# A change to a kernel

A Trainium2 kernel in raw Bass. Each change is traced through the code before it is run; then its result is given, and at the end why.

## The inputs

From the reference program:

~~~python
kernel_name = 'mk_adaln_d1_jaxref_r4_8b40f5'
~~~

The reference program's inputs, by name, type and shape:

~~~text
L0_attn_x: float32 [4, 1024, 256]
L0_attn_Wq: float32 [256, 256]
L0_attn_bq: float32 [256]
L0_attn_Wk: float32 [256, 256]
L0_attn_bk: float32 [256]
L0_attn_Wv: float32 [256, 256]
L0_attn_bv: float32 [256]
L0_ffn_gate_w: float32 [256, 8]
L0_ffn_dense_1_w: float32 [8, 1024, 256]
L0_ffn_dense_1_b: float32 [8, 1024]
L0_ffn_dense_2_w: float32 [8, 256, 512]
L0_ffn_dense_2_b: float32 [8, 256]
L0_c: float32 [4, 256]
L0_wmod: float32 [256, 1536]
~~~

## The kernel

This version passes the check below. Parts that the changes do not touch are left out, as marked.

~~~python
import math
from contextlib import ExitStack
import numpy as np
import concourse.bass as bass
from concourse import mybir
ALU = mybir.AluOpType
ACT = mybir.ActivationFunctionType
F32 = mybir.dt.float32
BF16 = mybir.dt.bfloat16
FP16 = mybir.dt.float16
I32 = mybir.dt.int32
U32 = mybir.dt.uint32
AX_X = mybir.AxisListType.X
P = 128
BATCH, SEQ, D = 4, 1024, 256
TOKENS = BATCH * SEQ
KD = D // P
EXPERTS, HID = 8, 512
KF = HID // P
TOP_K = 2
BLK = 512
NBLK = TOKENS // BLK
TPB = BLK // P
TILES = TOKENS // P
PAIRS = TOKENS * TOP_K
PCOLS = PAIRS // P
SUB = 2
MT = SUB * P
MOE_TILES = PAIRS // MT + EXPERTS - 1
SLOT_COLS = SUB * MOE_TILES
ROW = 2 * D + 4
OUT_ROWS = TOKENS + SUB * P
# ... lines 33 to 57 left out
def adaln_moe_kernel(nc, x, wqkv, bqkv, gate_w, w1, b1, w2, b2, c_t, wmod, dft, idft, ident, tri, iota, ramp, out):
    place, order = psum_plan()
    ROT = 4
    h_scratch = nc.dram_tensor("h_scratch", (TOKENS, ROW), I32).ap()
    mod_tab = nc.dram_tensor("mod_tab", (BATCH, 4, D), I32).ap()
    x_blk = x.rearrange("(t j p) d -> t p j d", p=P, j=TPB)
    out_blk = out[0:TOKENS, :].rearrange("(t j p) d -> t p j d", p=P, j=TPB)
# ... lines 65 to 67 left out
    with ExitStack() as ctx:
        def sb(name, shape, dt=F32):
            return ctx.enter_context(nc.sbuf_tensor(name, shape, dt))
        def sem(name):
            return ctx.enter_context(nc.semaphore(name))
        def sems(name, n):
            return [sem(f"{name}{i}") for i in range(n)]
        w1_sb = sb("w1_sb", [P, 2, EXPERTS * KD * 2 * HID], FP16)
        w_stage = sb("w_stage", [P, 2, WCH])
        ident_sb = sb("ident_sb", [P, P])
        ident_h = sb("ident_h", [P, P], FP16)
        ident_sw = sb("ident_sw", [P, P])
        ident_neg = sb("ident_neg", [P, P], FP16)
        gb_bc = sb("gb_bc", [P, 2, D])
        gates = sb("gates", [P, TILES, EXPERTS])
        best = sb("best", [P, TILES, 8])
        best_i = sb("best_i", [P, TILES, 8], U32)
        iota_all = sb("iota_all", [P, P + 1])
        iota_sb = iota_all[:, 0:P]
# ... lines 87 to 91 left out
        def carve(n):
            cursor[0] += n
            assert cursor[0] <= REGION, cursor
            return region[:, cursor[0] - n:cursor[0]]
# ... lines 96 to 113 left out
        h2_parts = carve(TPB * D).bitcast(FP16).rearrange("p (j a d) -> p j a d", j=TPB, a=2)
        h2_rows = h2_parts.rearrange("p j a d -> p (j a d)").bitcast(I32).rearrange("p (j d) -> p j d", j=TPB)
        mod_bc = carve(BATCH * 3 * D).rearrange("p (b m d) -> p b m d", b=BATCH, m=3)
        NF = 2 * P + 1
# ... lines 118 to 120 left out
        gate_h = carve(KD * EXPERTS).bitcast(FP16).rearrange("p (a k e) -> p a k e", a=2, k=KD)
# ... lines 122 to 149 left out
        w2_sb = carve(EXPERTS * KF * D).bitcast(FP16).rearrange("p (a n) -> p a n", a=2)
        xg_raw = carve(XG * SUB * ROW)
        xg = xg_raw.bitcast(FP16).rearrange("p (s u d) -> p s u d", s=XG, u=SUB)
        xg_rows = xg_raw.bitcast(I32).rearrange("p (s u d) -> p s u d", s=XG, u=SUB)
        xg_t = carve(2 * SUB * D).bitcast(FP16).rearrange("p (s c n) -> p s c n", s=2, c=2 * KD)
        gs = carve(SUB * HID).rearrange("p (f n) -> p f n", f=KF)
        vv = carve(2 * SUB * HID).rearrange("p (s f n) -> p s f n", s=2, f=KF)
        hid = carve(2 * SUB * HID).bitcast(FP16).rearrange("p (s a f n) -> p s a f n", s=2, a=2, f=KF)
        b1_t = carve(EXPERTS * 2 * KF).rearrange("p (e a q) -> p e a q", e=EXPERTS, a=2)
        b2_bc = carve(EXPERTS * D)
        y_sb = w_stage[:, 1, 0:2 * SUB * D].rearrange("p (s u d) -> p s u d", s=2, u=SUB)
        gather_idx = carve(SLOT_COLS).bitcast(I32)
        scatter_idx = carve(SLOT_COLS).bitcast(I32)
        te_word = carve(SIX + 1).bitcast(I32)
        second = carve(SLOT_COLS)
        pw_now = carve(2 * SUB).rearrange("p (s u) -> p s u", s=2)
        te_cmp = carve(TE * EXPERTS).rearrange("p (i e) -> p i e", e=EXPERTS)
        perm = carve(3 * SLOT_COLS).rearrange("p (a i) -> p a i", a=3)
        tile_e = carve(TE)
        words = carve(SIX + 1)
        spare = carve(SUB)
        pw_tmp = carve(2 * TILES).rearrange("p (a t) -> p a t", a=2)
        pw_row = carve(4 * TILES).rearrange("p (t a) -> p t a", a=4)
# ... lines 173 to 179 stand in the diff
        ramp_i = ramp_sb[:, 0:P * PCOLS].rearrange("p (i c) -> p i c", c=PCOLS)
        ramp_c = ramp_sb[:, P * PCOLS:]
        C1 = 2 * TPB * (NBLK - 2)
        C2 = PCOLS - C1
        picked = carve(EXPERTS * (C1 + 2) // 2).bitcast(BF16)[:, 0:EXPERTS * (C1 + 1)].rearrange("p (e c) -> p e c", e=EXPERTS)
        keep = carve(EXPERTS * (C1 + 2) // 2).bitcast(BF16)[:, 0:EXPERTS * (C1 + 1)].rearrange("p (e c) -> p e c", e=EXPERTS)
        ahead = carve(EXPERTS * (C1 + 2) // 2).bitcast(BF16)[:, 0:EXPERTS * (C1 + 1)].rearrange("p (e c) -> p e c", e=EXPERTS)
        picked2 = carve(EXPERTS * (C2 + 2) // 2).bitcast(BF16)[:, 0:EXPERTS * (C2 + 1)].rearrange("p (e c) -> p e c", e=EXPERTS)
        keep2 = carve(EXPERTS * (C2 + 2) // 2).bitcast(BF16)[:, 0:EXPERTS * (C2 + 1)].rearrange("p (e c) -> p e c", e=EXPERTS)
        ahead2 = carve(EXPERTS * (C2 + 2) // 2).bitcast(BF16)[:, 0:EXPERTS * (C2 + 1)].rearrange("p (e c) -> p e c", e=EXPERTS)
        sel = carve(PCOLS * EXPERTS).rearrange("p (c e) -> p c e", e=EXPERTS)
        pick = carve(PCOLS)
        rank = carve(PCOLS)
        rank_i = carve(2 * PCOLS).bitcast(I32).rearrange("p (a c) -> p a c", a=2)
        rank_hi = carve(PCOLS)
        lo16 = carve(PCOLS // 2).bitcast(FP16)
        hi16 = carve(PCOLS // 2).bitcast(FP16)
        offset = carve(PCOLS)
        small = carve(6 * EXPERTS).rearrange("p (a e) -> p a e", e=EXPERTS)
        pcol1 = carve(2)
        assert cursor[0] <= extra_at, (cursor, extra_at)
        ps = ctx.enter_context(nc.psum_tensor("ps", [P, 8, 512], F32))
        TP, OUT, ROT0 = 0, 2, 4
        def rot(item):
            return ps[:, ROT0 + place[item] % ROT, :]
        c_in, sca_in, wmod_in, wraw_in, bq_in, ident_in, const_in, bias_in, mod_out, mod_in = (sem(n) for n in (
            "c_in sca_in wmod_in wraw_in bq_in ident_in const_in bias_in mod_out mod_in").split())
        x_in = sems("x_in", XS)
        x2_out, h2_out = sem("x2_out"), sem("h2_out")
        (sig_done, silu_done, sca_mm, sca_copied, sca_ready, pe_setup, act_setup, mod_mm, mod_copied, mod_ready, ga_ready,
         ln1_stats, ln1_agg, ln1_var, ln1_std, ln1_rstd, n_ready, tp_done, ht_ready, z_mm, z_ready, sq_ready,
         mag_ready, root_ready, eps_ready, den_ready, all_ready, rec_ready, rkv_ready, rq_ready, uk_ready,
         prod_ready, scan_ready, uq_ready, x1_ready, g_ready, nymm, ny_read, ny_absd, ny_rec, ny_unitd, ny_kvd,
         pre_mm, tot_read, ny_sum, ny_done, row_mm, row_ready, idft_done, x2_ready, ln2_stats,
         ln2_agg, ln2_var, ln2_std, ln2_rstd, h2_mid, h2_ready, tp2_done, h2t_ready, gate_mm, gate_ready) = (
            sem(n) for n in (
                "sig_done silu_done sca_mm sca_copied sca_ready pe_setup act_setup mod_mm mod_copied mod_ready ga_ready "
                "ln1_stats ln1_agg ln1_var ln1_std ln1_rstd n_ready tp_done ht_ready z_mm z_ready sq_ready "
                "mag_ready root_ready eps_ready den_ready all_ready rec_ready rkv_ready rq_ready uk_ready "
                "prod_ready scan_ready uq_ready x1_ready g_ready nymm ny_read ny_absd ny_rec ny_unitd ny_kvd "
# ... lines 220 to 228 stand in the diff
        w_in = sems("w_in", 4)
        iota_in, gb_in = sem("iota_in"), sem("gb_in")
        w_lo = sems("w_lo", 2)
        lo_mm, w_hi, gate_split, h2_hi, h2_lo, hid_hi, y_mid = (sem(n) for n in (
            "lo_mm w_hi gate_split h2_hi h2_lo hid_hi y_mid").split())
        gathered = sems("gathered", XG)
        xgt, scattered = sems("xgt", 2), sems("scattered", 2)
        pw_set, pw_ready, gb_out, pw_out, spare_out = (sem(n) for n in (
            "pw_set pw_ready gb_out pw_out spare_out").split())
        (up_g, up_v, gs_ready, gs_clip, v_ready, h_ready, hid_ready, down_done,
         y_ready, b1_ready) = (sem(n) for n in (
            "up_g up_v gs_ready gs_clip v_ready h_ready hid_ready down_done "
            "y_ready b1_ready").split())
        block = ctx.enter_context(nc.Block())
        def bank_free(e, item):
            n = place[item] - ROT
            if n >= 0:
                kind, t, i = order[n]
                s, v = {"z": (z_ready, 6 * t + i + 1), "ny": (ny_read, t + 1), "pre": (ny_sum, 2 * t + 2),
                        "gate": (gate_ready, t + 1), "row": (row_ready, t + 1)}[kind]
# ... lines 249 to 252 left out
        LAST = NBLK - 1
# ... lines 254 to 259 left out
        def load_weights(sp, n):
            if n in (18, 19):
                sp.wait_ge(prod_ready, 2 * NBLK)
            elif n >= 20:
                sp.wait_ge(w_lo[n % 2], 2 * (n // 2 - 1))
            elif n >= 2:
                sp.wait_ge(w_lo[n % 2], 2 * (n // 2))
# ... lines 267 to 275 left out
        def _(sp):
# ... lines 277 to 291 left out
            for t in range(LAST):
# ... lines 293 to 298 left out
                if t != 2 and b < BATCH:
                    sp.wait_ge(gb_in, 16 * (b // 2 + 1))
                    gain = gb_bc[:, b % 2, :].bitcast(I32).unsqueeze(1).to_broadcast([P, SEQ // P, D])
                    sp.dma_start(hs_gb[b], gain).then_inc(gb_out, 16)
                if t == BATCH + 1:
                    sp.dma_start(out[TOKENS:OUT_ROWS, :].rearrange("(u p) d -> p u d", p=P), gb_bc[:, 0:SUB, :]).then_inc(spare_out, 16)
# ... lines 305 to 309 left out
                else:
# ... lines 311 to 313 left out
                    sp.dma_start(ramp_sb, ramp.partition_broadcast(P)).then_inc(ramp_in, 16)
# ... lines 315 to 339 left out
        def _(pe):
            def transform_weights():
                pe.wait_ge(wraw_in, 32)
                for c in range(3):
                    for kd in range(KD):
                        for ke in range(KD):
                            mm = pe.matmul(ps[:, c * KD + kd, 0:NF], wraw[:, c, ke, kd * P:(kd + 1) * P],
                                           dft_sb[:, ke, :], start=(ke == 0), stop=(ke == KD - 1))
                        mm.then_inc(pe_setup, 1)
                scale_columns()
                pe.wait_ge(bq_in, 32)
                for r in range(3):
                    for ke in range(KD):
                        lhs = dft_sb[:, ke, r * P:(r + 1) * P] if r < 2 else alt_rep
                        mm = pe.matmul(ps[:, 6, 3 * r:3 * r + 3], lhs, bq_sb[:, ke, :],
                                       start=(ke == 0), stop=(ke == KD - 1))
                mm.then_inc(pe_setup, 1)
            def scale_columns():
                pe.wait_ge(sca_in, 16)
                pe.wait_ge(silu_done, 1)
                for w in range(2):
                    for kd in range(KD):
                        for ke in range(KD):
                            at = w * D + kd * P
                            mm = pe.matmul(ps[:, 7, (w * KD + kd) * BATCH:(w * KD + kd + 1) * BATCH],
                                           wmod_sb[:, ke, at:at + P], c_silu[:, ke, :],
                                           start=(ke == 0), stop=(ke == KD - 1))
                mm.then_inc(sca_mm, 1)
            def modulation_rows():
                pe.wait_ge(wmod_in, 16)
                for half in range(2):
                    for ke in range(KD):
                        mm = pe.matmul(ps[0:BATCH, OUT + half, :], c_silu[:, ke, :],
                                       wmod_sb[:, ke, (2 + 2 * half) * D:(4 + 2 * half) * D],
                                       start=(ke == 0), stop=(ke == KD - 1))
                    mm.then_inc(mod_mm, 1)
            def transpose_rows(src, t, done):
                for k in range(KD):
                    for j in range(TPB):
                        mm = pe.transpose(ps[:, TP + k, j * P:(j + 1) * P], src[:, j, k * P:(k + 1) * P],
                                          ident_sb[:])
                    mm.then_inc(done, 1)
            def project(t):
# ... lines 383 to 389 left out
                if t >= 1:
                    pe.wait_ge(w_lo[1], 2 * t)
# ... lines 392 to 395 left out
                for i in range(6):
                    c, r = i // 2, i % 2
                    bank_free(pe, ("z", t, i))
                    for k in range(KD):
                        mm = pe.matmul(rot(("z", t, i)), w_spec[:, c, k, r * P:(r + 1) * P], h_t[:, k, :],
                                       start=(k == 0), stop=(k == KD - 1))
                    mm.then_inc(z_mm, 1)
                bank_free(pe, ("ny", t, 0))
                for j in range(TPB):
                    for k in range(KD):
                        mm = pe.matmul(rot(("ny", t, 0))[:, 3 * j:3 * j + 3], h_t[:, k, j * P:(j + 1) * P],
                                       w_spec[:, :, k, 2 * P], start=(k == 0), stop=(k == KD - 1))
                mm.then_inc(nymm, 1)
# ... lines 409 to 416 left out
            def gate_rows(t):
                pe.wait_ge(h2_lo, t + 1)
                pe.wait_ge(ht_ready, KD * min(t + 4, NBLK))
                pe.wait_ge(w_lo[1], 2 * (t + 3))
                for k in range(KD):
                    bank = ps[:, TP + k, :].bitcast(FP16)
                    for a in (HI, LO):
                        for j in range(TPB):
                            mm = pe.transpose(bank[:, a * BLK + j * P:a * BLK + (j + 1) * P],
                                              h2_parts[:, j, a, k * P:(k + 1) * P], ident_h[:])
                    mm.then_inc(tp2_done, 1)
            def gate(t):
                pe.wait_ge(h2t_ready, KD * (t + 1))
                bank_free(pe, ("gate", t, 0))
                for j in range(TPB):
                    n = 0
                    for k in range(KD):
                        cols = h_t[:, k, :].bitcast(FP16)
                        for xa, wa in SPLIT:
                            mm = pe.matmul(rot(("gate", t, 0))[:, j * EXPERTS:(j + 1) * EXPERTS],
# ... lines 437 to 439 left out
                mm.then_inc(gate_mm, 1)
            def low_weights(t):
                pe.wait_ge(gate_split, 4)
                for i in range(4):
                    n, at = 2 * t + i // 2, (i % 2) * BLK
                    pe.wait_ge(w_hi, n + 1)
                    if i >= 2:
                        pe.wait_ge(w_lo[0], 2 * t + i - 1)
                    pe.matmul(ps[:, TP + i % 2, :], ident_sw[:], staged(n)[:, at:at + BLK], start=True, stop=False)
                    pe.matmul(ps[:, TP + i % 2, :], ident_neg[:], parts_of(n)[HI][:, at:at + BLK],
                              start=False, stop=True).then_inc(lo_mm, 1)
            def nyquist_row(t):
                pe.wait_ge(ny_done, t + 1)
                bank_free(pe, ("row", t, 0))
                for j in range(TPB):
                    mm = pe.transpose(rot(("row", t, 0))[0:1, j * P:(j + 1) * P], ny_g[:, j:j + 1], ident_sb[:])
                mm.then_inc(row_mm, 1)
            def inverse(t):
# ... lines 458 to 464 left out
                for j in range(TPB):
                    cols = ps[:, OUT + j // 2, (j % 2) * D:(j % 2 + 1) * D]
                    pe.matmul(cols, ident_sb[:], x_sb[:, t % XS, j, :], start=True, stop=False)
                    for r in range(2):
                        mm = pe.matmul(cols, prod[:, 0, r, j * P:(j + 1) * P], idft_ga[:, r, :],
                                       start=False, stop=(r == 1))
                    if t == LAST and j == 1:
                        mm.then_inc(l_idft, 1)
                mm.then_inc(idft_done, 1)
# ... lines 474 to 479 left out
            def rank_late():
                pe.wait_ge(late_ready, 1)
                bank = rot(("row", LAST, 0))
                cols = bank[:, 0:EXPERTS * C2].rearrange("p (e c) -> p e c", e=EXPERTS)
                pe.matmul(cols, tri_b[:, 0, :], picked2[:, :, 1:C2 + 1], start=True, stop=False)
                pe.matmul(cols, tri_b[:, 1, :], ahead2[:, :, 0:C2], start=False, stop=True)
                pe.matmul(bank[:, EXPERTS * C2:EXPERTS * (C2 + 1)], tri_b[:, 1, :], ahead2[:, :, C2],
                          start=True, stop=True).then_inc(late_mm, 1)
            def last_rows(h):
                pe.wait_ge(l_lo, h + 1)
                for k in range(KD):
                    bank = ps[:, TP + k, :].bitcast(FP16)
                    for a in (HI, LO):
                        for j in (2 * h, 2 * h + 1):
                            mm = pe.transpose(bank[:, a * BLK + j * P:a * BLK + (j + 1) * P],
                                              h2_parts[:, j, a, k * P:(k + 1) * P], ident_h[:])
                    mm.then_inc(l_tp, 1)
            def last_gate(h):
                pe.wait_ge(l_ht, KD * (h + 1))
                bank_free(pe, ("gate", LAST, 0))
                for j in (2 * h, 2 * h + 1):
                    n = 0
                    for k in range(KD):
                        cols = h_t[:, k, :].bitcast(FP16)
                        for xa, wa in SPLIT:
                            mm = pe.matmul(rot(("gate", LAST, 0))[:, j * EXPERTS:(j + 1) * EXPERTS],
                                           cols[:, xa * BLK + j * P:xa * BLK + (j + 1) * P], gate_h[:, wa, k, :],
                                           start=(n == 0), stop=(n == 3 * KD - 1))
                            n += 1
                mm.then_inc(l_gate, 1)
            def place_pairs():
# ... lines 511 to 521 stand in the diff
                if t + 1 < NBLK:
                    project(t + 1)
                if t == -1:
                    modulation_rows()
                if t >= 2:
                    gate_rows(t - 2)
                if 0 <= t < NBLK:
                    nyquist_sums(t)
                if t >= 2:
                    gate(t - 2)
                low_weights(t + 1)
                if 0 <= t < NBLK:
                    nyquist_row(t)
                    inverse(t)
            rank_early()
            gate_rows(LAST - 1)
            gate(LAST - 1)
            for h in range(2):
                last_rows(h)
                last_gate(h)
            rank_late()
            low_weights(9)
            place_pairs()
            low_weights(10)
            YB, GV = 2, 4
            def first_rows(t):
                pe.wait_ge(gathered[t], 16 * SUB)
                bank = ps[:, 3 - t, :].bitcast(FP16)
                for u in range(SUB):
                    for c in range(2 * KD):
                        mm = pe.transpose(bank[:, c * MT + u * P:c * MT + (u + 1) * P], xg[:, t, u, c * P:(c + 1) * P],
                                          ident_h[:])
                mm.then_inc(first_tp, 1)
            def up(t, s, e, rows):
                if rows is None:
                    pe.wait_ge(first_x, t + 1)
                else:
                    pe.wait_ge(xgt[s], 16 * SUB * rows)
                for half in range(2):
                    for a, freed, done in ((0, gs_ready, up_g), (1, v_ready, up_v)):
                        if not isinstance(t, int) or t >= 1:
                            pe.wait_ge(freed, 2 * t + half - 1)
                        for f in (2 * half, 2 * half + 1):
                            n = 0
                            for k in range(KD):
                                for wa in (HI, LO):
                                    w = w1_sb[:, wa, bass.ds(e * (KD * 2 * HID) + (k * 2 + a) * HID + f * P, P)]
                                    for xa in (HI, LO)[:2 - wa]:
                                        mm = pe.matmul(ps[:, GV + 2 * half + a, (f % 2) * MT:(f % 2 + 1) * MT], w,
# ... lines 571 to 573 left out
                        mm.then_inc(done, 1)
            def down(t, s, e):
# ... lines 576 to 578 left out
                for u in range(SUB):
                    n = 0
                    for k in range(KF):
                        for wa in (HI, LO):
                            w = w2_sb[:, wa, bass.ds(e * (KF * D) + k * D, D)]
                            for xa in (HI, LO)[:2 - wa]:
                                mm = pe.matmul(ps[:, YB + s, u * D:(u + 1) * D], hid[:, s, xa, k, u * P:(u + 1) * P], w,
                                               start=(n == 0), stop=(n == 3 * KF - 1))
                                n += 1
                mm.then_inc(down_done, 1)
# ... lines 589 to 602 left out
            for i in range(2):
                pe.wait_ge(w_lo[i], W_CHUNKS)
# ... lines 605 to 615 left out
        def _(act):
# ... lines 617 to 627 left out
            def weights_in():
                for n in range(6):
                    act.wait_ge(pe_setup, n + 1)
                    nc.scalar.activation(w_spec[:, n // KD, n % KD, :], ps[:, n, 0:NF], ACT.Copy).then_inc(act_setup, 1)
# ... lines 632 to 634 left out
                nc.scalar.activation(sca_t.rearrange("p w k b -> p (w k b)"), ps[:, 7, 0:4 * BATCH],
                                     ACT.Copy).then_inc(sca_copied, 1)
                act.wait_ge(pe_setup, 7)
                nc.scalar.activation(bias_f, ps[:, 6, 0:9], ACT.Copy).then_inc(act_setup, 1)
            def modulation_rows():
                for half in range(2):
                    act.wait_ge(mod_mm, half + 1)
                    nc.scalar.activation(mod_rows[:, 2 * half:2 * half + 2, :],
                                         ps[0:BATCH, OUT + half, :].rearrange("b (m d) -> b m d", m=2),
                                         ACT.Copy).then_inc(mod_copied, 1)
# ... lines 645 to 647 left out
            def spectra(t):
# ... lines 649 to 651 left out
                for k in range(KD):
# ... lines 653 to 657 left out
                    nc.scalar.activation(h_t[:, k, :], ps[:, TP + k, :], ACT.Identity,
                                         bias=sca_t[:, 0, k, b:b + 1],
                                         scale=sca_t[:, 1, k, b:b + 1]).then_inc(ht_ready, 1)
# ... lines 661 to 683 left out
            def gate_rows(t):
                for k in range(KD):
# ... lines 686 to 688 left out
                    nc.scalar.activation(h_t[:, k, :].bitcast(FP16), ps[:, TP + k, :].bitcast(FP16),
                                         ACT.Copy).then_inc(h2t_ready, 1)
            def gate(t):
                act.wait_ge(gate_mm, t + 1)
                nc.scalar.activation(gates[:, t * TPB:(t + 1) * TPB, :],
                                     rot(("gate", t, 0))[:, 0:TPB * EXPERTS].rearrange("p (j e) -> p j e", j=TPB),
                                     ACT.Copy, scale=1.0 / (SX * SW)).then_inc(gate_ready, 1)
            def residual(t):
# ... lines 697 to 699 left out
                nc.scalar.activation(x2, ps[:, OUT:OUT + 2, :].rearrange("p a (j d) -> p (a j) d", d=D),
                                     ACT.Copy).then_inc(x2_ready, 1)
            def split_rows(t):
# ... lines 703 to 708 left out
                nc.scalar.activation(h2_parts[:, :, HI, :], x2, ACT.Copy).then_inc(h2_hi, 1)
            def split_weights(n):
# ... lines 711 to 713 left out
                nc.scalar.activation(parts_of(n)[HI], staged(n), ACT.Copy, scale=SW).then_inc(w_hi, 1)
            def low_weights(t):
# ... lines 716 to 719 left out
                for i in range(4):
                    act.wait_ge(lo_mm, 4 * t + i + 1)
                    nc.scalar.activation(parts_of(2 * t + i // 2)[LO][:, (i % 2) * BLK:(i % 2 + 1) * BLK],
                                         ps[:, TP + i % 2, :], ACT.Copy).then_inc(w_lo[i // 2], 1)
            def last_residual(h):
                act.wait_ge(l_idft if h == 0 else idft_done, 1 if h == 0 else NBLK)
                act.wait_ge(nymm, NBLK)
                nc.scalar.activation(x_last[:, 2 * h:2 * h + 2, :],
                                     ps[:, OUT + h, :].rearrange("p (j d) -> p j d", d=D), ACT.Copy).then_inc(l_x2, 1)
            def last_std(h):
                act.wait_ge(l_var, h + 1)
                nc.scalar.activation(rstd[:, 2, 2 * h:2 * h + 2], rstd[:, 2, 2 * h:2 * h + 2], ACT.Sqrt).then_inc(l_std, 1)
            def last_split(h):
                act.wait_ge(l_h2, 2 * h + 2)
                act.wait_ge(h2_out, 16 * LAST)
                act.wait_ge(tp2_done, KD * LAST)
                nc.scalar.activation(h2_parts[:, 2 * h:2 * h + 2, HI, :], x2[:, 2 * h:2 * h + 2, :],
                                     ACT.Copy).then_inc(l_hi, 1)
            def last_rows(h):
                for k in range(KD):
                    act.wait_ge(l_tp, KD * h + k + 1)
                    both = [v.bitcast(FP16).rearrange("p (a n) -> p a n", a=2)[:, :, h * 2 * P:(h + 1) * 2 * P]
                            for v in (h_t[:, k, :], ps[:, TP + k, :])]
                    nc.scalar.activation(both[0], both[1], ACT.Copy).then_inc(l_ht, 1)
            def last_gate(h):
                act.wait_ge(l_gate, h + 1)
                at = LAST * TPB + 2 * h
# ... lines 747 to 756 stand in the diff
                                     ACT.Copy).then_inc(first_x, 1)
            def nyquist_row(t):
                act.wait_ge(row_mm, t + 1)
                act.wait_ge(g_ready, 2 * (t + 1))
                nc.scalar.activation(prod[0:1, 0, IM, :], rot(("row", t, 0))[0:1, :], ACT.Copy).then_inc(row_ready, 1)
            weights_in()
            project(1)
            spectra(0)
            for t in range(-1, NBLK):
                if t + 1 < NBLK:
                    evacuate(t + 1)
                if t == LAST:
                    residual(t - 1)
                if t >= 2:
                    gate_rows(t - 2)
                if t == -1:
                    split_weights(0)
                    split_weights(1)
                    modulation_rows()
# ... lines 776 to 785 left out
                    roots(t + 1)
                if t + 2 < NBLK:
                    spectra(t + 2)
                if 1 <= t <= NBLK:
                    split_rows(t - 1)
                split_weights(2 * t + 4)
                split_weights(2 * t + 5)
            last_residual(0)
            last_std(0)
            last_residual(1)
            last_std(1)
            gate_rows(LAST - 1)
            gate(LAST - 1)
            for h in range(2):
                last_split(h)
            for n in (20, 21):
                split_weights(n)
            for h in range(2):
                last_rows(h)
                last_gate(h)
# ... lines 806 to 813 stand in the diff
                split_weights(n)
            def gate_half(t, e):
                for half in range(2):
                    act.wait_ge(up_g, 2 * t + half + 1)
                    if half == 0 and (not isinstance(t, int) or t >= 1):
                        act.wait_ge(h_ready, t)
                    for f in range(2):
                        ins = nc.scalar.activation(gs[:, 2 * half + f, :], ps[:, 4 + 2 * half, f * MT:(f + 1) * MT],
                                                   ACT.Gelu_apprx_sigmoid, scale=1.0 / SUP,
                                                   bias=b1_t[:, bass.ds(e, 1), 0, 2 * half + f])
                    ins.then_inc(gs_ready, 1)
            def high(t, s):
                act.wait_ge(h_ready, t + 1)
                if not isinstance(t, int) or t >= 2:
                    act.wait_ge(down_done, t - 1)
                nc.scalar.activation(hid[:, s, HI], vv[:, s], ACT.Copy, scale=SH / SUP).then_inc(hid_hi, 1)
            def experts(n):
                word = act.value_load(te_word[0:1, bass.ds(n, 1)], min_val=0, max_val=8 ** (XG + 1) - 1)
                return [word >> (3 * m) & 7 for m in range(XG + 1)]
            def six_turns(n):
# ... lines 834 to 855 left out
        def _(dve):
# ... lines 857 to 876 left out
            def modulation():
                dve.wait_ge(mod_copied, 2)
                g = mod_rows[:, 0::3, :]
                V.tensor_scalar(mod_tmp, g, 0.0, 2.0, ALU.is_ge, ALU.mult).then_inc(mod_ready, 1)
# ... lines 881 to 910 left out
            def nyquist_units(t):
                dve.wait_ge(nymm, t + 1)
                V.tensor_tensor(ny, rot(("ny", t, 0))[:, 0:3 * TPB].rearrange("p (j c) -> p j c", j=TPB),
                                bias_f[:, 6:9].unsqueeze(1).to_broadcast([P, TPB, 3]), ALU.add).then_inc(ny_read, 1)
# ... lines 915 to 941 left out
            def bind(t):
# ... lines 943 to 959 left out
                V.tensor_tensor(z[:, s, QRY], z[:, s, QRY], mag[:, s, QRY, :].unsqueeze(1).to_broadcast([P, 2, BLK]),
                                ALU.mult).then_inc(uq_ready, 1)
                V.tensor_tensor(uk, z[:, s, KEY], mag[:, s, KEY, :].unsqueeze(1).to_broadcast([P, 2, BLK]),
# ... lines 963 to 966 left out
                for a in range(2):
                    V.tensor_tensor(prod[:, a], z[:, s, VAL], uk[:, a, :].unsqueeze(1).to_broadcast([P, 2, BLK]),
# ... lines 969 to 1031 left out
            def done(*group):
                for ins in group:
                    ins.then_inc(route, 1)
                steps[0] += len(group)
                dve.wait_ge(route, steps[0])
            def experts_of(pairs, hot):
                return (pick[:, pairs].unsqueeze(1).to_broadcast([P, EXPERTS, hot]),
                        iota_sb[:, 0:EXPERTS].unsqueeze(2).to_broadcast([P, EXPERTS, hot]))
            def picks(first, last, hot, mask, count):
                tiles = slice(first // 2, last // 2)
                done(V.tensor_copy(pick[:, first:last].rearrange("p (t k) -> p t k", k=TOP_K),
                                   best_i[:, tiles, 0:TOP_K]), V.memset(mask, 1.0))
                done(V.tensor_tensor(hot[:, :, 1:last - first + 1], *experts_of(slice(first, last), last - first),
# ... lines 1045 to 1050 left out
            def own_rank(first, last):
                return V.tensor_reduce(rank[:, first:last], sel[:, first:last, :], AX_X, ALU.add)
# ... lines 1053 to 1059 left out
            def rank_place(first, last):
                return V.scalar_tensor_tensor(out=lo16[:, first:last], in0=rank_hi[:, first:last], scalar=-float(P),
                                              in1=rank[:, first:last], op0=ALU.mult, op1=ALU.add)
            def low_hot(first, last):
                n = last - first
                V.tensor_tensor(lo_hot[:, :, first:last], ramp_i[:, :, first:last],
                                lo16[:, first:last].unsqueeze(1).to_broadcast([P, P, n]), ALU.is_equal
                                ).then_inc(lo_made, 1)
            def early_picks():
                dve.wait_ge(iota_in, 16)
                dve.wait_ge(top_idx, NBLK - 2)
                done(V.memset(picked[:, :, 0:1], 0.0), V.tensor_scalar(pcol1[:, 0:1], pcol, 1.0, None, ALU.add))
                picks(0, C1, picked, keep, ahead).then_inc(early_ready, 1)
            def early_ranks():
                dve.wait_ge(early_ready, 1)
                done(V.tensor_copy(picked2[:, :, 0], ahead[:, :, C1]))
                dve.wait_ge(early_mm, 1)
                cols = rot(("gate", LAST - 2, 0))[:, 0:EXPERTS * C1].rearrange("p (e c) -> p e c", e=EXPERTS)
                done(own_counts(0, C1, cols, picked))
                done(own_rank(0, C1))
                done(whole_rank(0, C1))
                done(rank_row(0, C1))
                done(rank_row_f(0, C1))
# ... lines 1083 to 1088 stand in the diff
                V.reciprocal(rstd[:, 2, :], rstd[:, 2, :]).then_inc(ln2_rstd, 1)
                dve.wait_ge(x2_out, 16 * (t + 1))
                for j in range(TPB):
                    V.scalar_tensor_tensor(out=x2[:, j, :], in0=x2[:, j, :], scalar=mv[:, 1, j, 0:1],
                                           in1=mod_bc[:, b, 2, :], op0=ALU.subtract, op1=ALU.mult).then_inc(h2_mid, 1)
                dve.wait_ge(ln2_rstd, t + 1)
                for j in range(TPB):
                    dve.wait_ge(h2_mid, TPB * t + j + 1)
                    V.scalar_tensor_tensor(out=x2[:, j, :], in0=x2[:, j, :], scalar=rstd[:, 2, j:j + 1],
                                           in1=mod_bc[:, b, 1, :], op0=ALU.mult, op1=ALU.add).then_inc(h2_ready, 1)
            ln1_moments(0)
            ln1_rows(0)
            scale_columns()
            ln1_moments(1)
            gate_parts()
            for t in range(-1, NBLK):
                if 0 <= t < NBLK:
                    nyquist_units(t)
                    bind(t)
                if t >= 1:
# ... lines 1109 to 1142 left out
            picks(C1, PCOLS, picked2, keep2, ahead2).then_inc(late_ready, 1)
            done(V.memset(pw_row, 0.0))
            dve.wait_ge(w_exp, 1)
            done(V.tensor_scalar(pw_tmp[:, 0, :], pw_tmp[:, 1, :], 1.0, None, ALU.add))
            done(V.reciprocal(pw_row[:, :, 0], pw_tmp[:, 0, :]))
            done(V.tensor_tensor(pw_tmp[:, 1, :], pw_row[:, :, 0], pw_tmp[:, 1, :], ALU.mult))
            V.tensor_tensor(pw_row[:, :, 1], pw_tmp[:, 1, :], pw_row[:, :, 0], ALU.subtract).then_inc(pw_ready, 1)
            dve.wait_ge(late_mm, 1)
            bank = rot(("row", LAST, 0))
            cols = bank[:, 0:EXPERTS * C2].rearrange("p (e c) -> p e c", e=EXPERTS)
            count, tiles, in_use, upto, begin = (small[:, i, :] for i in range(5))
            done(own_counts(C1, PCOLS, cols, picked2),
                 V.tensor_scalar(count.bitcast(I32), bank[:, EXPERTS * C2:EXPERTS * (C2 + 1)], float(MT - 1), None,
                                 ALU.add))
            done(own_rank(C1, PCOLS),
                 V.tensor_scalar(tiles.bitcast(I32), count.bitcast(I32), 8, None, ALU.logical_shift_right))
            done(whole_rank(C1, PCOLS), V.tensor_copy(in_use, tiles.bitcast(I32)))
            done(rank_row(C1, PCOLS), V.tensor_tensor_scan(upto, in_use, in_use, 0.0, ALU.add, ALU.bypass))
            done(rank_row_f(C1, PCOLS), V.tensor_tensor(begin, upto, in_use, ALU.subtract))
            done(rank_place(C1, PCOLS), V.tensor_scalar(begin, begin, float(SUB), None, ALU.mult))
            for first, last, hot in ((0, C1, picked), (C1, PCOLS, picked2)):
                n = last - first
                done(V.tensor_tensor(sel[:, first:last, :].rearrange("p c e -> p e c"), hot[:, :, 1:n + 1],
                                     begin.unsqueeze(2).to_broadcast([P, EXPERTS, n]), ALU.mult))
            done(V.tensor_reduce(offset, sel, AX_X, ALU.add))
            done(V.tensor_tensor(hi16, rank_hi, offset, ALU.add))
            low_hot(C1, PCOLS)
# ... lines 1170 to 1183 stand in the diff
            done(V.tensor_scalar(tile_e, tile_e, float(EXPERTS - 1), None, ALU.min))
            sixes = tile_e.rearrange("p (n m) -> p n m", m=XG)
            done(V.tensor_copy(words, sixes[:, 0:SIX + 1, 0]))
            for m in range(1, XG):
                done(V.scalar_tensor_tensor(out=words, in0=sixes[:, 0:SIX + 1, m], scalar=float(8 ** m), in1=words,
                                            op0=ALU.mult, op1=ALU.add))
            V.scalar_tensor_tensor(out=te_word, in0=sixes[:, 1:SIX + 2, 0], scalar=float(8 ** XG), in1=words,
                                   op0=ALU.mult, op1=ALU.add).then_inc(tiles_ready, 1)
# ... lines 1192 to 1201 stand in the diff
                                   ALU.is_equal, ALU.mult) for u in range(SUB)])
            V.scalar_tensor_tensor(out=scatter_idx, in0=perm[:, 1, :], scalar=-1.0, in1=perm[:, 2, :],
                                   op0=ALU.add, op1=ALU.add).then_inc(tiles_ready, 1)
            dve.wait_ge(tiles_ready, 3)
            dve.wait_ge(bias_in, 16 * 2)
            V.tensor_scalar(b1_t[:, :, 1, :], b1_t[:, :, 1, :], 1.0, SUP, ALU.add, ALU.mult).then_inc(b1_ready, 1)
            dve.wait_ge(b1_ready, 1)
            for n in (22, 23):
                dve.wait_ge(w_hi, n + 1)
                hi, lo = parts_of(n)
                V.scalar_tensor_tensor(out=lo, in0=staged(n), scalar=SW, in1=hi,
                                       op0=ALU.mult, op1=ALU.subtract).then_inc(w_lo[n % 2], 2)
            flat = xg_raw.rearrange("p (s u d) -> p s u d", s=XG, u=SUB)
            gains, weights = flat[:, :, :, D:2 * D], flat[:, :, :, 2 * D:2 * D + 2]
            def hidden(t, s, e):
                for half in range(2):
                    dve.wait_ge(up_v, 2 * t + half + 1)
                    for f in range(2):
                        ins = V.tensor_scalar(vv[:, s, 2 * half + f, :], ps[:, 5 + 2 * half, f * MT:(f + 1) * MT],
                                              b1_t[:, bass.ds(e, 1), 1, 2 * half + f], (LIMIT + 1.0) * SUP,
# ... lines 1222 to 1233 left out
            def rows_out(t, s, q, e, free):
                for u in range(SUB):
                    V.tensor_scalar(pw_now[:, s, u:u + 1], weights[:, q, u, 1:2], second[:, bass.ds(SUB * t + u, 1)],
# ... lines 1237 to 1240 left out
                for u in range(SUB):
                    V.scalar_tensor_tensor(out=y_sb[:, s, u, :], in0=ps[:, 2 + s, u * D:(u + 1) * D],
# ... lines 1243 to 1273 left out
        def _(pool):
# ... lines 1275 to 1298 left out
            def gather(t, u):
                at = SUB * t + u
                if t >= XG:
                    if t - XG < 2:
                        pool.wait_ge(first_tp, t - XG + 1)
# ... lines 1304 to 1326 left out
                    gather(t, u)
            for t in range(MOE_TILES):
                for u in range(SUB):
                    scatter(t, u)
                if t + XG < MOE_TILES:
                    for u in range(SUB):
                        gather(t + XG, u)
def constants():
    f32 = np.float32
    e, k = np.arange(D), np.arange(P)
    turn = 2.0 * np.pi * ((e[:, None] * k[None, :]) % D) / D
    alt = np.where(e % 2 == 0, 1.0, -1.0)
    dft = np.concatenate([np.cos(turn), -np.sin(turn), alt[:, None]], axis=1).astype(f32)
    inv_re = np.cos(turn).T * np.where(k == 0, 1.0, 2.0)[:, None] / D
    inv_im = -np.sin(turn).T * 2.0 / D
    inv_im[0] = alt / D
    idft = np.stack([inv_re, inv_im], axis=1).astype(f32)
    i = np.arange(P)
    tri = np.zeros((P, 4, P), f32)
    tri[:, 0] = i[:, None] <= i[None, :]
# ... lines 1347 to 1353 stand in the diff
def kernel(L0_attn_x, L0_attn_Wq, L0_attn_bq, L0_attn_Wk, L0_attn_bk, L0_attn_Wv, L0_attn_bv, L0_ffn_gate_w,
           L0_ffn_dense_1_w, L0_ffn_dense_1_b, L0_ffn_dense_2_w, L0_ffn_dense_2_b, L0_c, L0_wmod):
    import concourse.bacc as bacc
    from concourse.bass_utils import run_bass_kernel_spmd
    def rows(a):
        a = np.asarray(a)
        return a.reshape(-1, P, a.shape[-1]).transpose(1, 0, 2)
    w1 = np.asarray(L0_ffn_dense_1_w).reshape(EXPERTS, HID, 2, KD, P)
    w2 = np.asarray(L0_ffn_dense_2_w).reshape(EXPERTS, D, KF, P)
    arrays = {
        "x": np.asarray(L0_attn_x).reshape(TOKENS, D),
        "wqkv": np.stack([rows(w) for w in (L0_attn_Wk, L0_attn_Wv, L0_attn_Wq)], axis=1),
        "bqkv": np.stack([np.asarray(b).reshape(KD, P).T for b in (L0_attn_bk, L0_attn_bv, L0_attn_bq)], axis=2),
        "gate_w": rows(L0_ffn_gate_w),
        "w1": w1.transpose(4, 0, 3, 2, 1).reshape(P, -1),
        "b1": np.asarray(L0_ffn_dense_1_b).reshape(EXPERTS, KF, P, 2).transpose(2, 0, 3, 1).reshape(P, -1),
        "w2": w2.transpose(3, 0, 2, 1).reshape(P, -1),
        "b2": np.asarray(L0_ffn_dense_2_b).reshape(-1),
        "c_t": rows(np.asarray(L0_c).T),
        "wmod": rows(L0_wmod),
# ... lines 1374 to 1377 left out
    for name, a in arrays.items():
        a = np.ascontiguousarray(a)
# ... lines 1380 to 1384 left out
    return r.results[0]["out_rows"][0:TOKENS].reshape(BATCH, SEQ, D)
~~~

## The check

Each version is built for the chip and then run in the instruction-level simulator with its race detector on. The run must end, and the outputs must be finite and agree with the reference within bounds. A version can fail by a data race, a semaphore race, a deadlock, NaN or inf, wrong values, a read of memory that it has not written, or a refusal by the build. The simulator fills memory that was never written with NaN and refuses most reads of bytes that still belong to an earlier tile. The race detector takes semaphore waits and drains, with what follows from them, as order. Queue order serves between TensorE's matmuls and transposes, except in the row-tile case below; on another engine it does not order a compute instruction's write after an earlier compute instruction's read, whatever the distance. It also counts as data races, when nothing orders them, two engines on one PSUM bank and 32-partition quadrant, reads included; two matmuls from different row tiles of one tiling mode into one bank and quadrant; and two Pool instructions in which different Q7 cores both read or both write the same 16 partitions, the cores being counted from each operand's start partition. A wait on an engine's compute instruction covers its earlier compute instructions. Most reads of SBUF or PSUM bytes last written under another tensor's name are refused, padding included.

## Change 1, to the kernel above

~~~diff
--- before.py
+++ after.py
@@ -173,7 +173,13 @@
         assert cursor[0] <= extra_at + 2 * WCH + 8 * BLK
         cursor[0] = extra_at + 2 * WCH + 8 * BLK
         hi_hot = carve(SLOT_COLS * PCOLS // 2).bitcast(FP16).rearrange("p (i c) -> p i c", c=PCOLS)
-        hi_val = carve(SLOT_COLS * PCOLS).bitcast(FP16).rearrange("p (a i c) -> p a i c", a=2, c=PCOLS)
+        hi_val = carve(SLOT_COLS * PCOLS // 2).bitcast(FP16).rearrange("p (i c) -> p i c", c=PCOLS)
+        PARTS = 4
+        PC = PCOLS // PARTS
+        in_part = carve(PCOLS // 2).bitcast(FP16)
+        part_at = carve(PARTS)
+        placed = carve(PARTS * SLOT_COLS).rearrange("p (q i) -> p q i", q=PARTS)
+        placed_k = carve(PARTS * SLOT_COLS).rearrange("p (q i) -> p q i", q=PARTS)
         cursor[0] = EXPERTS * KF * D
         lo_hot = carve(P * PCOLS // 2).bitcast(FP16).rearrange("p (i c) -> p i c", c=PCOLS)
         ramp_sb = carve((P + 1) * PCOLS // 2).bitcast(FP16)
@@ -220,9 +226,9 @@
                 "pre_mm tot_read ny_sum ny_done row_mm row_ready idft_done x2_ready ln2_stats "
                 "ln2_agg ln2_var ln2_std ln2_rstd h2_mid h2_ready tp2_done h2t_ready gate_mm gate_ready").split())
         (route, w_exp, perm_mm, tiles_ready, w_sub, top_max, top_idx, ramp_in, early_ready, early_mm, late_ready,
-         late_mm, lo_made, hi_made, row_made, col_made, first_tp, first_x) = (
+         late_mm, lo_made, hi_made, row_made, first_tp, first_x) = (
             sem(n) for n in ("route w_exp perm_mm tiles_ready w_sub top_max top_idx ramp_in early_ready early_mm "
-                             "late_ready late_mm lo_made hi_made row_made col_made first_tp first_x").split())
+                             "late_ready late_mm lo_made hi_made row_made first_tp first_x").split())
         (l_idft, l_x2, l_stats, l_agg, l_var, l_std, l_rstd, l_mid, l_h2, l_hi, l_lo, l_tp, l_ht, l_gate, l_gates) = (
             sem(n) for n in ("l_idft l_x2 l_stats l_agg l_var l_std l_rstd l_mid l_h2 l_hi l_lo l_tp l_ht "
                              "l_gate l_gates").split())
@@ -511,11 +517,11 @@
                 pe.wait_ge(l_x2, 2)
                 pe.wait_ge(lo_made, 2)
                 for c in range(PCOLS):
-                    if c % C2 == 0:
-                        pe.wait_ge(row_made, c // C2 + 1)
-                        pe.wait_ge(col_made, c // C2 + 1)
-                    mm = pe.matmul(ps[:, OUT, 0:2 * SLOT_COLS].rearrange("p (a i) -> p a i", a=2), lo_hot[:, :, c],
-                                   hi_val[:, :, :, c], start=(c == 0), stop=(c == PCOLS - 1))
+                    q = c // PC
+                    if c % PC == 0:
+                        pe.wait_ge(row_made, q + 1)
+                    mm = pe.matmul(ps[:, OUT, q * SLOT_COLS:(q + 1) * SLOT_COLS], lo_hot[:, :, c], hi_val[:, :, c],
+                                   start=(c % PC == 0), stop=(c % PC == PC - 1))
                 mm.then_inc(perm_mm, 1)
             transform_weights()
             for t in range(-1, NBLK):
@@ -747,10 +753,6 @@
                 cols = rot(("gate", LAST, 0))[:, 2 * h * EXPERTS:(2 * h + 2) * EXPERTS]
                 nc.scalar.activation(gates[:, at:at + 2, :], cols.rearrange("p (j e) -> p j e", j=2),
                                      ACT.Copy, scale=1.0 / (SX * SW)).then_inc(l_gates, 1)
-            def column_part(q):
-                act.wait_ge(hi_made, q + 1)
-                nc.scalar.activation(hi_val[:, 0, :, q * C2:(q + 1) * C2], hi_hot[:, :, q * C2:(q + 1) * C2],
-                                     ACT.Copy, scale=pcol1[:, 0:1]).then_inc(col_made, 1)
             def first_rows(t):
                 act.wait_ge(first_tp, t + 1)
                 nc.scalar.activation(xg_t[:, t].rearrange("p c n -> p (c n)"), ps[:, 3 - t, :].bitcast(FP16),
@@ -806,8 +808,6 @@
             act.wait_ge(w_sub, 1)
             nc.scalar.activation(pw_tmp[:, 1, :], pw_tmp[:, 0, :], ACT.Exp).then_inc(w_exp, 1)
             low_weights(9)
-            for q in range(PCOLS // C2):
-                column_part(q)
             nc.scalar.activation(pcol1[:, 1:2], pcol1[:, 0:1], ACT.Gelu_apprx_sigmoid)
             low_weights(10)
             for n in (22, 23):
@@ -1083,6 +1083,8 @@
                 done(rank_place(0, C1))
                 dve.wait_ge(ramp_in, 16)
                 low_hot(0, C1)
+                done(V.tensor_scalar(in_part, ramp_c, pcol1[:, 0:1], None, ALU.add),
+                     V.tensor_scalar(part_at, iota_sb[:, 0:PARTS], float(P * PC // TOP_K), None, ALU.mult))
             def ln2_rows(t):
                 b = t // 2
                 dve.wait_ge(ln2_std, t + 1)
@@ -1170,14 +1172,14 @@
             dve.wait_ge(h2_out, 16 * NBLK)
             dve.wait_ge(x2_out, 16 * NBLK)
             dve.wait_ge(idft_done, NBLK)
-            for q in range(PCOLS // C2):
-                part = slice(q * C2, (q + 1) * C2)
-                wide = [P, SLOT_COLS, C2]
+            for q in range(PARTS):
+                part = slice(q * PC, (q + 1) * PC)
+                wide = [P, SLOT_COLS, PC]
                 V.tensor_tensor(hi_hot[:, :, part], ramp_i[:, 0:SLOT_COLS, part],
                                 hi16[:, part].unsqueeze(1).to_broadcast(wide), ALU.is_equal).then_inc(hi_made, 1)
                 dve.wait_ge(hi_made, q + 1)
-                V.tensor_tensor(hi_val[:, 1, :, part], hi_hot[:, :, part],
-                                ramp_c[:, part].unsqueeze(1).to_broadcast(wide), ALU.mult).then_inc(row_made, 1)
+                V.tensor_tensor(hi_val[:, :, part], hi_hot[:, :, part],
+                                in_part[:, part].unsqueeze(1).to_broadcast(wide), ALU.mult).then_inc(row_made, 1)
             done(V.tensor_tensor(te_cmp, iota_sb[:, 0:TE].unsqueeze(2).to_broadcast([P, TE, EXPERTS]),
                                  upto.unsqueeze(1).to_broadcast([P, TE, EXPERTS]), ALU.is_ge))
             done(V.tensor_reduce(tile_e, te_cmp, AX_X, ALU.add))
@@ -1192,10 +1194,15 @@
             done(*[V.tensor_scalar(spare[:, u:u + 1], pcol, float(TOKENS + u * P + 1), None, ALU.add)
                    for u in range(SUB)])
             dve.wait_ge(perm_mm, 1)
-            done(V.tensor_copy(perm[:, 1, :], ps[:, OUT, 0:SLOT_COLS]))
-            done(V.tensor_tensor(perm[:, 0, :], perm[:, 1, :], ps[:, OUT, SLOT_COLS:2 * SLOT_COLS], ALU.add))
-            done(V.tensor_scalar(second, perm[:, 0, :], float(TOKENS + 1), None, ALU.is_ge))
-            done(V.scalar_tensor_tensor(out=perm[:, 1, :], in0=second, scalar=-float(TOKENS), in1=perm[:, 0, :],
+            spots = ps[:, OUT, 0:PARTS * SLOT_COLS].rearrange("p (q i) -> p q i", q=PARTS)
+            done(V.scalar_tensor_tensor(out=placed, in0=spots, scalar=1.0,
+                                        in1=part_at.unsqueeze(2).to_broadcast([P, PARTS, SLOT_COLS]),
+                                        op0=ALU.is_ge, op1=ALU.mult),
+                 V.tensor_scalar(placed_k, spots, float(P * PC // TOP_K + 1), None, ALU.is_ge))
+            done(V.tensor_tensor(placed, placed, spots, ALU.add),
+                 V.tensor_reduce(second, placed_k.rearrange("p q i -> p i q"), AX_X, ALU.add))
+            done(V.tensor_reduce(perm[:, 0, :], placed.rearrange("p q i -> p i q"), AX_X, ALU.add))
+            done(V.scalar_tensor_tensor(out=perm[:, 1, :], in0=second, scalar=-float(P * PC // TOP_K), in1=perm[:, 0, :],
                                         op0=ALU.mult, op1=ALU.add))
             V.tensor_scalar(gather_idx, perm[:, 1, :], -1.0, 0.0, ALU.add, ALU.max).then_inc(tiles_ready, 1)
             done(*[V.tensor_scalar(perm[:, 2, u::SUB], perm[:, 1, u::SUB], 0.0, spare[:, u:u + 1],
@@ -1347,7 +1354,7 @@
     tri[:, 1] = 1.0
     tri[:, 3] = alt[:P, None]
     c = np.arange(PCOLS)
-    ramp = np.concatenate([np.repeat(i, PCOLS), P * (c // TOP_K + c % TOP_K * TILES)]).astype(np.float16)
+    ramp = np.concatenate([np.repeat(i, PCOLS), P * (c % 16 // TOP_K) + P * 8 * (c % TOP_K)]).astype(np.float16)
     iota = np.concatenate([np.broadcast_to(i, (P, P)), i[:, None]], axis=1).astype(f32)
     return {"dft": dft.reshape(KD, P, -1).transpose(1, 0, 2), "idft": idft, "ident": np.eye(P, dtype=f32),
             "tri": tri, "iota": iota, "ramp": ramp}
~~~

### Trace

1. The hunks in order:
- Carves: `hi_val` shrinks to `[P, 78, 64]` fp16. `in_part`, `part_at`, `placed` and `placed_k` are added behind it.
- Semaphores: `col_made` is gone.
- `place_pairs`: four column ranges of bank `OUT` (2) replace one group of 156 columns.
- ACT: `column_part` and its calls are gone.
- `early_ranks`: two DVE writes, to `in_part` and `part_at`.
- DVE part loop: `PC` = 16, one product per part from `in_part`.
- DVE decode of bank 2 is rewritten through `placed`, `placed_k`, `second` and `perm[:, 0]`.
- `constants`: the tail of `ramp` has new values.

2. Constants: `PCOLS` = 8192/128 = 64, `MOE_TILES` = 32+7 = 39, `SLOT_COLS` = 78, `C1` = 48, `C2` = 16. So `PC` = 16 and `P * PC // TOP_K` = 1024. The old loop already had four parts, since `PCOLS // C2` = 4.

3. Space in 4-byte words. Before: `hi_hot` 2496 plus `hi_val` 4992 = 7488. After: 2496 + 2496 + 32 + 4 + 312 + 312 = 5652. The area shrinks, and the next carve resets `cursor[0]` to 8192. No overflow arises.

4. Is fp16 exact? `ramp_c` is now 128·((c%16)//2) + 1024·(c%2), at most 896+1024 = 1920. Adding `pcol1[:, 0:1]` = p+1 gives at most 2048, and fp16 holds every integer up to 2048. At c=0, p=0 the value is 1; at c=31, p=127 it is 896+1024+128 = 2048; at c=63 it is 2048 too. The products are with 0 or 1, so they are exact.

5. Decode. Column c is tile c//2 = 8q + (c%16)//2, and 8 tiles are 1024 tokens. For a first choice, spot = local token + 1, in 1..1024; `placed_k` tests >= 1025 and gives 0. For a second choice the spot is 1025..2048 and gives 1. `placed` = (spot >= 1)·1024q + spot, and a slot holds one pair, so three of its four parts are zero. The sum minus 1024·`second` is token + 1. Example c=63, p=127: 3072+2048-1024 = 4096 = token 4095 + 1. An empty slot sums to 0, `gather_idx` clamps to 0, and the spare-row test still sees 0. Values agree with the old encoding for `second` and `perm[:, 1]`. `perm[:, 0]` has no other printed reader.

6. PSUM. Part q writes columns 78q to 78q+77; the last ends at 312, inside the 512 of one bank. Do four `start`s in one bank destroy earlier sums? The Trainium skill's PSUM page says `first_mm` clears bits over the whole bank and quadrants, not data, and harms only a group still open. Part q stops at c%16 == 15, before part q+1 starts, and matmuls complete in program order. The four ranges keep their data.

7. Handoff to PE. DVE increments `hi_made`, waits `q + 1`, then writes `hi_val[:, :, part]` with `row_made`. PE waits `row_made, q + 1` at c = 0, 16, 32, 48, the last value being 4. Nobody else writes `hi_val` now, so dropping `col_made` loses no producer. PE still waits `l_x2, 2` before bank 2 is overwritten.

8. What went with the ACT waits on `hi_made`? First, the Gelu on `pcol1[:, 0:1]` needs the DVE write made in `early_picks`. ACT's `low_weights(9)` waits `lo_mm` up to 40, which PE raises after `rank_late` waited `late_ready`; DVE raises that after `early_picks`, whose `done` awaited the write. Ordered. Second, do ACT's later writes into `w2_sb` lose an order behind `h2_out`? `low_weights(10)` waits `lo_mm` 41, which PE issues after `place_pairs` and its `row_made` waits, behind DVE's `h2_out`, `x2_out` and `idft_done` waits. The chain holds through PE, and `split_weights(22)` follows those waits.

9. `early_ranks` additions. `ramp_c` is behind `dve.wait_ge(ramp_in, 16)`; `iota_sb` is behind `iota_in`; `pcol1` is behind `done`. Both results go through `done`, so the later DVE reads are awaited too. The `[P, 1]` fp32 scalar against an fp16 stream is legal per the VectorE page.

10. Where do those two writes land? At offset 4992 words behind `extra_at + 2 * WCH + 8 * BLK`, formerly inside `hi_val`, which was written only after `h2_out`, `x2_out` and `idft_done` reached their totals. The new writes come before the first two waits. They follow `early_mm`; PE issues `rank_early` after `inverse(LAST)`, so the spectral products, including `prod`, have had their last PE reads. An overlap with `h2_parts` or `x_last` would be fatal, because the last block still uses them. The carve order of the phase-one buffers and `extra_at` are left out, so neither overlap nor its absence can be shown. The new area ends 1836 words sooner than the old one, so those waits may concern bytes past it. This stays open as the main risk.

11. Bank 2 readers. `spots` is `[P, 4, 78]`, one PSUM input per instruction: in0 of the `scalar_tensor_tensor`, the input of `tensor_scalar`, in1 of the add. `part_at` broadcast matches the shape. Outputs are fp32 in SBUF. Within each `done` group the outputs are disjoint and no member reads another's output: the add touches `placed`, the reduction reads `placed_k`. The in-place add uses identical patterns. The reduction of `placed` comes after both were awaited.

12. Can PE overwrite bank 2 too soon? `first_rows(1)` uses bank 3-1 = 2, but waits `gathered[1]`. The gathers take their rows from `gather_idx`, which DVE writes after every `spots` read is awaited. Pool's own wait for the index is in left-out lines and not touched by the diff. Nothing new is exposed here.

13. Weighing: arithmetic, accumulation groups, semaphore counts and operand rules hold. The riskiest new access is the early write of `in_part` and `part_at` into a late area. `dve.wait_ge(early_mm, 1)` covers the PE users of the spectral buffers, and the printed lines show no live buffer at those bytes. The forecast is a pass; the alternative would be a data race or clobbered values at that location.

Verdict before the run: it passes the check (chance of passing: 66 in 100).

### Result

The version failed with a data race.

~~~text
PsumBankConflict: PSUM bank conflict (core 0): PE WRITE(ps) and the earlier Activation READ(ps) both use PSUM bank 0, partitions 0-31, and nothing orders them: the earlier instruction is Activation instruction #248 and engine PE is only synchronized with Activation instructions through #247.
Prior Instruction I-7018 : ACT Activation wait:S[lo_mm]>=39 out=[dt.float16@region_set+13312:[[65680, 128], [1, 512]]] in=[dt.float32@ps_set:[[4096, 128], [1, 512]], 0, 1, 0] func=ActivationFunctionType.Copy  update:S[w_lo1]++1
Current Instruction I-1464 :  PE Matmult wait:S[w_hi]>=21 out=[dt.float32@ps_set:[[4096, 128], [1, 512]]] in=[dt.float32@w_stage_set:[[2048, 128], [1, 512]], dt.float32@ident_sw_set:[[128, 128], [1, 128]]] start_tensor_calc=True stop_tensor_calc=False tile_size=(128, 128) tile_position=(0, 0) 
~~~

## Trying a fix

The message pairs Activation #248, waiting `lo_mm` >= 39, with a PE matmul waiting `w_hi` >= 21. 39 = 4*9+2+1, so #248 is `low_weights(9)`, i = 2, on ACT, reading bank TP+0 = 0 and raising `w_lo[1]`. 21 = 20+1, so the matmul is the first of PE's `low_weights(10)`, which writes bank 0. PE's last wait on ACT is `w_lo[0]` >= 20 in `low_weights(9)`, i = 3; it covers i = 0 and 1, hence #247. ACT's `column_part` ran after `low_weights(9)`, so `pe.wait_ge(col_made, ...)` had ordered both bank reads. Deleting it set off the race; bank 1, read at i = 3, is open too. `w_lo[1]` >= 20 counts both reads. Earlier rounds get theirs in `project` and `gate_rows`; only this call lacks it, so the wait belongs here.

~~~diff
--- before.py
+++ after.py
@@ -549,4 +549,5 @@
             low_weights(9)
             place_pairs()
+            pe.wait_ge(w_lo[1], 20)
             low_weights(10)
             YB, GV = 2, 4
~~~

ACT raises `w_lo[1]` twice per round, so 20 is reached by `low_weights(9)` without anything from PE's round 10: no deadlock. Later increments, from ACT's round 10 and DVE's chunk 23, follow this wait, so they cannot race with it. The remaining risk is the early write of `in_part` and `part_at`, whose neighbours are in left-out lines, or wrong values at the end. The run got past that write without a race, which favours a pass. Chance of passing: 85 in 100.

The patched version passed the check.

The run confirms that the added wait closes the race, and that the decode and the early writes pass the check; the patched version was not run on a chip. The patch cures: it waits for the reads themselves and keeps the whole change. `pe.wait_ge(w_lo[1], 2 * t)` at the head of PE's `low_weights` would serve too. "PE's last wait on ACT" is inexact: `pe.wait_ge(l_x2, 2)` comes later, for an earlier ACT event.

## Why change 1 failed

The check's rule decides: two engines on one PSUM bank and quadrant need an order, reads included. Before the change, ACT's `column_part` gave it, since a wait on a compute instruction covers that engine's earlier compute instructions. The Trainium skill's PSUM page gives the chip's side: overlapping accesses raise `PSUM_COLLISION` and corrupt reads. By the code, a late reader would find the new product; the 64 matmuls of `place_pairs` may often hide it.

The trace in hindsight. Step 7 went wrong. It closed `col_made` with "Nobody else writes `hi_val` now, so dropping `col_made` loses no producer", which treats the semaphore as a guard of `hi_val` only. Step 8 then asked what ACT lost with its `hi_made` waits, but never what PE lost with its `col_made` waits. It even used `low_weights(9)` and `low_weights(10)` for ACT's order without checking who frees banks 0 and 1 between them.

The clue was printed: the update `.then_inc(w_lo[i // 2], 1)` on ACT, beside PE's lone wait on `w_lo[0]` in `low_weights`, shows two copies of each turn that this function leaves uncovered. Before turns 3 to 9 `gate_rows` waits for `w_lo[1], 2 * (t + 3)`, and before turns 1 and 2 `project` waits for `w_lo[1], 2 * t`; no such wait stood before turn 10.

Steps 10 and 13 ranked the early writes of `in_part` and `part_at` as the main risk, and step 13 forecast a pass without a check of banks 0 and 1. The patched version has those same writes and passed the check. The arithmetic of steps 3 to 6 recounts correctly.

To carry over. When a change removes a semaphore between two engines, list every earlier instruction of the signalling engine that the wait also covered, and check that some other order still stands between them and the next conflicting access, by the waiting engine or by one ordered through it, to the PSUM banks and quadrants or the SBUF bytes that they read or wrote.
